# Rescheduling the first-block prologue: W1 load reductions, sign passes, mask counts, widening lead and early layer-1 steps

A Trainium2 kernel in Tile, reviewed for correctness before it was run.

## The reference

~~~python
import numpy as np
import jax
import jax.numpy as jnp
def _softmax(x, axis=-1):
    return jax.nn.softmax(x, axis=axis)
def _gelu(x):
    return jax.nn.gelu(x, approximate=True)
def _silu(x):
    return jax.nn.silu(x)
def _sigmoid(x):
    return jax.nn.sigmoid(x)
def _layernorm(x, axis=-1, eps=1e-05):
    m = jnp.mean(x, axis=axis, keepdims=True)
    v = jnp.var(x, axis=axis, keepdims=True)
    return (x - m) / jnp.sqrt(v + eps)
def _scatter_add(tgt, idx, src, axis=0):
    return tgt.at[idx].add(src)
def _segment_sum(src, seg, n):
    return jax.ops.segment_sum(src, seg, n)
kernel_name = 'mk_adaln_ffn_d1_seqx_r4_644fcb'
def setup_inputs(seed: int=0):
    np.random.seed(seed)
    _w = jnp.asarray
    def _rec_inputs():
        import jax
        import jax.numpy as jnp
        _rk = jax.random.key(seed)
        x = -7.109e-05 + 0.9999 * jax.random.normal(jax.random.fold_in(_rk, 1), (128, 64, 512), jnp.float32)
        _lenS = 64 - jax.random.randint(jax.random.fold_in(_rk, 7), (128,), 0, max(1, 64 // 4) + 1, jnp.int32)
        _lenS2 = 64 - jax.random.randint(jax.random.fold_in(_rk, 8), (128,), 0, max(1, 64 // 4) + 1, jnp.int32)
        itok_B_1_198 = jax.random.randint(jax.random.fold_in(_rk, 11), (128,), 1, 199, jnp.int32)
        return (x, itok_B_1_198)
    x, itok_B_1_198 = _rec_inputs()
    def _L0_cond_setup():
        import jax, jax.numpy as jnp
        import numpy as np
        B, C, T = (128, 64, 512)
        S, D = (200, 64)
        key = jax.random.key(seed)
        k1, k2, k3 = jax.random.split(key, 3)
        x = jax.random.normal(k1, (B, C, T), dtype=jnp.float32)
        conditions = jax.random.randint(k2, (B,), 0, S, dtype=jnp.int64)
        weights = jax.random.normal(k3, (S, C, D), dtype=jnp.float32) / jnp.sqrt(jnp.float32(C))
        return {'x': x, 'conditions': conditions, 'weights': weights}
    _L0_cond_all = _L0_cond_setup()
    _L0_cond_in = {k: v for k, v in _L0_cond_all.items() if k in ('weights',)}
    del _L0_cond_all
    def _L0_ffn_setup():
        import jax, jax.numpy as jnp
        import numpy as np
        THRESHOLD = 0.05
        ACT_BITS = 4
        QMAX = 2 ** (ACT_BITS - 1) - 1
        EPS = 1e-08
        def ternarize(W, threshold):
            absW = jnp.abs(W)
            delta = threshold * jnp.max(absW)
            mask = absW > delta
            n = jnp.maximum(jnp.sum(mask), 1)
            alpha = jnp.sum(jnp.where(mask, absW, 0.0)) / n
            Wt = alpha * jnp.sign(W) * mask
            return W + jax.lax.stop_gradient(Wt - W)
        def ternary_linear(x, W, b, threshold=THRESHOLD):
            Wq = ternarize(W, threshold)
            return jnp.einsum('bsd,hd->bsh', x, Wq) + b
        def fp4_activation(x):
            scale = jnp.max(jnp.abs(x)) / QMAX + EPS
            q = jnp.clip(jnp.round(x / scale), -QMAX, QMAX) * scale
            return x + jax.lax.stop_gradient(q - x)
        key = jax.random.key(seed)
        k1, k2, k3, k4, k5 = jax.random.split(key, 5)
        B, S, D, H = (2, 1024, 512, 2048)
        x = jax.random.normal(k1, (B, S, D), dtype=jnp.float32)
        W1 = jax.random.normal(k2, (H, D), dtype=jnp.float32) * (1.0 / np.sqrt(D))
        b1 = jax.random.normal(k3, (H,), dtype=jnp.float32) * 0.02
        W2 = jax.random.normal(k4, (D, H), dtype=jnp.float32) * (1.0 / np.sqrt(H))
        b2 = jax.random.normal(k5, (D,), dtype=jnp.float32) * 0.02
        return {'x': x, 'W1': W1, 'b1': b1, 'W2': W2, 'b2': b2}
    _L0_ffn_all = _L0_ffn_setup()
    _L0_ffn_in = {k: v for k, v in _L0_ffn_all.items() if k in ('W1', 'b1', 'W2', 'b2')}
    del _L0_ffn_all
    return {'x': x, 'itok_B_1_198': itok_B_1_198, 'L0_cond_weights': _L0_cond_in['weights'], 'L0_ffn_W1': _L0_ffn_in['W1'], 'L0_ffn_b1': _L0_ffn_in['b1'], 'L0_ffn_W2': _L0_ffn_in['W2'], 'L0_ffn_b2': _L0_ffn_in['b2']}
def reference(x, itok_B_1_198, L0_cond_weights, L0_ffn_W1, L0_ffn_b1, L0_ffn_W2, L0_ffn_b2):
    import jax
    import jax.numpy as jnp
    def _L0_cond_ref(x, conditions, weights):
        import jax, jax.numpy as jnp
        import numpy as np
        B, C, T = (128, 64, 512)
        S, D = (200, 64)
        w = weights[conditions]
        return jnp.einsum('bct,bcd->bdt', x, w)
    def _L0_ffn_ref(x, W1, b1, W2, b2):
        import jax, jax.numpy as jnp
        import numpy as np
        THRESHOLD = 0.05
        ACT_BITS = 4
        QMAX = 2 ** (ACT_BITS - 1) - 1
        EPS = 1e-08
        def ternarize(W, threshold):
            absW = jnp.abs(W)
            delta = threshold * jnp.max(absW)
            mask = absW > delta
            n = jnp.maximum(jnp.sum(mask), 1)
            alpha = jnp.sum(jnp.where(mask, absW, 0.0)) / n
            Wt = alpha * jnp.sign(W) * mask
            return W + jax.lax.stop_gradient(Wt - W)
        def ternary_linear(x, W, b, threshold=THRESHOLD):
            Wq = ternarize(W, threshold)
            return jnp.einsum('bsd,hd->bsh', x, Wq) + b
        def fp4_activation(x):
            scale = jnp.max(jnp.abs(x)) / QMAX + EPS
            q = jnp.clip(jnp.round(x / scale), -QMAX, QMAX) * scale
            return x + jax.lax.stop_gradient(q - x)
        h = ternary_linear(x, W1, b1)
        h = jax.nn.gelu(h, approximate=False)
        y = ternary_linear(h, W2, b2)
        return fp4_activation(y)
    x = x + _L0_ffn_ref(_L0_cond_ref(x, itok_B_1_198, L0_cond_weights), L0_ffn_W1, L0_ffn_b1, L0_ffn_W2, L0_ffn_b2)
    return x
_drawn_inputs = setup_inputs
def setup_inputs(seed=0):
    import zlib
    import numpy as np
    out = dict(_drawn_inputs(seed))
    spreads = {}
    factors = {}
    for name, (base, spread) in spreads.items():
        noise = np.random.default_rng([zlib.crc32(name.encode()), seed]).standard_normal(out[name].shape)
        drawn = base * np.exp(spread * noise) if base else spread * noise
        out[name] = jnp.asarray(drawn.astype(out[name].dtype))
    for name, factor in factors.items():
        out[name] = (out[name] * factor).astype(out[name].dtype)
    return out
~~~

## The kernel before

This version passed the check below.

Parts that the change does not touch are left out, as marked.

~~~python
from contextlib import ExitStack
import concourse.bass as bass
import concourse.tile as tile
from concourse import bass_isa, mybir
from concourse._compat import with_exitstack
from concourse.masks import make_identity
F32 = mybir.dt.float32
BF16 = mybir.dt.bfloat16
F32R = mybir.dt.float32r
F8 = mybir.dt.float8e4
F16 = mybir.dt.float16
I8 = mybir.dt.int8
I32 = mybir.dt.int32
AF = mybir.ActivationFunctionType
ALU = mybir.AluOpType
AX = mybir.AxisListType
PSUM = bass.MemoryType.PSUM
P = 128
THRESHOLD = 0.05
QMAX = 7.0
EPS = 1e-8
UP = 64.0
class InOrder:
    def __init__(self, tc, engine):
        self._tc, self._engine = tc, engine
    def __getattr__(self, name):
        make = getattr(self._engine, name)
        return lambda *args, **kw: self._tc.keep_in_program_order(make(*args, **kw))
@with_exitstack
def tile_cond_ternary_ffn(
# ... lines 31 to 33 left out
    conditions: bass.AP,
    weights: bass.AP,
    W1: bass.AP,
    b1: bass.AP,
    W2: bass.AP,
    b2: bass.AP,
    out: bass.AP,
):
    nc = tc.nc
    pe, act, dve, pool, sp = (
        InOrder(tc, e) for e in (nc.tensor, nc.scalar, nc.vector, nc.gpsimd, nc.sync)
    )
    B, C, T = x.shape
    S, _, D = weights.shape
    NT = T // P
    NH = W1.shape[1]
    assert 2 * C == P and 2 * D == P and C == D and W1.shape == (P, NH, NT, P)
    PAIRS = 4
    BLK = PAIRS * P
    NB = B // (2 * PAIRS)
    NG = 4
    GH = NH // NG
    WCH = GH * T
    LAG = 2
    SEVEN = range(2, 14)
    KNOWN = NB - 2
    AWAY = 2
    HALF = BLK // 2
    ADDED = [3, 4, 5, 6, 7, 12, 13, 14]
    const = ctx.enter_context(tc.tile_pool(name="const", bufs=1))
    big = ctx.enter_context(tc.tile_pool(name="big", bufs=20))
    gather = ctx.enter_context(tc.tile_pool(name="gather", bufs=1))
    half = ctx.enter_context(tc.tile_pool(name="half", bufs=8))
    quarter = ctx.enter_context(tc.tile_pool(name="quarter", bufs=4))
    ps_c = ctx.enter_context(tc.tile_pool(name="ps_c", bufs=2, space=PSUM))
    ps_h = ctx.enter_context(tc.tile_pool(name="ps_h", bufs=2, space=PSUM))
    ps_y = ctx.enter_context(tc.tile_pool(name="ps_y", bufs=1, space=PSUM))
    dram = ctx.enter_context(tc.tile_pool(name="dram", bufs=1, space=bass.MemoryType.DRAM))
    y_dram = [
        dram.tile([P, PAIRS, T], F32, tag=f"y{n}", name=f"y_dram_{n}") for n in range(NB - 1)
    ]
    x_blk = x.rearrange("(n j p) c t -> n (p c) j t", j=PAIRS, p=2)
    out_blk = out.rearrange("(n j p) c t -> n (p c) j t", j=PAIRS, p=2)
    def pair_of_pairs(h):
        return slice(h * PAIRS // 2, (h + 1) * PAIRS // 2)
    def load_x(n):
        xt = big.tile([P, PAIRS, T], F32, tag="big", name=f"xt_{n}")
        for h in range(2):
            js = pair_of_pairs(h)
            sp.dma_start(out=xt[:, js, :], in_=x_blk[n][:, js, :])
        return [xt[:, pair_of_pairs(h), :] for h in range(2)]
    def half_x(n, h):
        xt = half.tile([P, PAIRS // 2, T], F32, tag="half", name=f"xt_{n}_{h}")
        sp.dma_start(out=xt, in_=x_blk[n][:, pair_of_pairs(h), :])
        return xt
    def split_x(n):
        return [half_x(n, h) for h in range(2)]
    first = big.tile([P, 4, P], F32, tag="big", name="first")
    cond_i, cond_f, wrap = (first[:, i, : B // 2] for i in range(3))
    cond_i = cond_i.bitcast(I32)
    sp.dma_start(out=cond_i, in_=conditions)
    nat1, nat2 = [], []
    PIECES = [[slice(0, 2), slice(2, GH)]] * 3
    PIECES.append([slice(0, 2), slice(2, 3), slice(3, GH)])
    W1f = W1.rearrange("p k c h -> p k (c h)")
    for g in range(NG):
        w = big.tile([P, GH, T], F32, tag="big", name=f"nat1_{g}")
        for ks in PIECES[g]:
            sp.dma_start(out=w[:, ks, :], in_=W1f[:, g * GH :, :][:, ks, :])
        nat1.append(w)
    x_next = load_x(0)
    b1t = const.tile([P, NH], F32)
    sp.dma_start(out=b1t, in_=b1)
    for g in range(NG):
        w = big.tile([P, GH, T], F32, tag="big", name=f"nat2_{g}")
        sp.dma_start(out=w, in_=W2[:, g * GH : (g + 1) * GH, :])
        nat2.append(w)
    b2b = const.tile([P, T], F32)
    sp.dma_start(out=b2b, in_=b2.partition_broadcast(P))
    ones_b = const.tile([P, P], BF16)
    pool.memset(ones_b, 1.0)
    ident_f = const.tile([P, P], F32)
    make_identity(nc, ident_f)
    ones_f = const.tile([P, P], F32)
    pool.memset(ones_f, 1.0)
    unused = const.tile([P, 1], F32)
    act.activation(unused, ones_f[:, :1], AF.Gelu)
    chan = const.tile([P, 1], I32)
    for h in range(2):
        pool.iota(chan[h * C : (h + 1) * C, :], pattern=[[0, 1]], base=0, channel_multiplier=1)
    chan_f = const.tile([P, 1], F32)
    dve.tensor_copy(chan_f, chan)
    rows = const.tile([P, B // 2], I32)
    dve.tensor_copy(cond_f, cond_i)
    dve.tensor_scalar(wrap, cond_f, 0.0, float(S), ALU.is_lt, ALU.mult)
    dve.tensor_tensor(cond_f, cond_f, wrap, ALU.add)
    dve.tensor_scalar(cond_f, cond_f, 0.0, float(S - 1), ALU.max, ALU.min)
    dve.tensor_scalar(rows, cond_f, float(C), chan_f, ALU.mult, ALU.add)
    def half_of(h):
        return slice(h * C, (h + 1) * C)
    table = weights.rearrange("s c d -> (s c) d")
    diag = const.tile([P, PAIRS, P], F32)
    pool.memset(diag, 0.0)
    def fetch(n, j):
        pair = n * PAIRS + j
        if j == 0:
            gathered[n] = gather.tile([P, PAIRS, D], F32, tag="wg", name=f"wg_{n}")
        pool.indirect_dma_start(
            out=gathered[n][:, j, :],
            out_offset=None,
            in_=table,
            in_offset=bass.IndirectOffsetOnAxis(ap=rows[:, pair : pair + 1], axis=0),
        )
    def place(n, j):
        for h in range(2):
            out = diag[half_of(h), j, h * D : (h + 1) * D]
            pool.tensor_scalar(out, gathered[n][half_of(h), j, :], UP, None, ALU.mult)
    def place_all(n):
        for h in range(2):
            out = diag[half_of(h), :, h * D : (h + 1) * D]
            pool.tensor_scalar(out, gathered[n][half_of(h)], UP, None, ALU.mult)
    gathered = {}
    def parts(n):
        return [
            big.tile([P, NT, BLK], t, tag="big", name=f"x{k}_{n}")
            for k, t in enumerate((F32R, F16))
        ]
    def split(src, hi, lo, engine=dve):
        act.copy(hi, src)
        engine.tensor_tensor(lo, src, hi, ALU.subtract)
    def pair_of(xt, j):
        return xt[j // 2][:, j % 2, :]
    def mix(xp, j, pc):
        for c in range(NT):
            pe.matmul(
                out=pc[:, c, :],
                lhsT=xp[:, c * P : (c + 1) * P],
                rhs=diag[:, j, :],
                start=True,
                stop=True,
            )
    def condition(n, j, xp, two):
        pc = ps_c.tile([P, NT, P], F32, tag="pc", name=f"pc_{n}_{j}")
        mix(xp, j, pc)
        split(pc, *(t[:, :, j * P : (j + 1) * P] for t in two))
    def spread(top1, out, wide_top, space=ps_c, tag="pc"):
        dve.tensor_copy(wide_top, top1.to_broadcast([P, P]))
        tops = space.tile([P, P], F32, tag=tag, name=f"tops_{out.name}")
        pe.transpose(tops, wide_top, ident_f)
        return tops
    def thresholds(w, top, room):
        top1 = const.tile([P, 1], F32, name=f"top1_{w}")
        dve.tensor_reduce(top1, top, AX.X, ALU.max)
        delta = const.tile([P, 1], F32, name=f"delta_{w}")
        tops = spread(top1, delta, room)
        yield
        dve.tensor_reduce(delta, tops, AX.X, ALU.max)
        dve.tensor_scalar(delta, delta, THRESHOLD, None, ALU.mult)
        minus = const.tile([P, 1], F32, name=f"minus_{w}")
        dve.tensor_scalar(minus, delta, -1.0, None, ALU.mult)
        yield delta, minus
    def alpha_of(w, sums, count):
        dve.tensor_scalar(count, count, 1.0, None, ALU.max)
        dve.reciprocal(count, count)
        alpha = const.tile([P, 1], F32, name=f"alpha_{w}")
        dve.tensor_tensor(alpha, sums, count, ALU.mult)
        return alpha
    def flat(w):
        return w.rearrange("p a b -> p (a b)")
    signs = [big.tile([P, 2, WCH], BF16, tag="big", name=f"signs_{i}") for i in range(2)]
    masks = [big.tile([P, 2, WCH], BF16, tag="big", name=f"masks_{i}") for i in range(2)]
    terns = [big.tile([P, 2, WCH], BF16, tag="big", name=f"terns_{i}") for i in range(2)]
    junk = big.tile([P, 2, WCH], BF16, tag="big", name="junk")
    above = junk[:, 0, :]
    top_1 = const.tile([P, sum(map(len, PIECES))], F32)
    sums1 = const.tile([P, NG], F32)
    def group1(tiles, g):
        return tiles[g // 2][:, g % 2, :]
    def sign1(g, part=slice(0, WCH)):
        act.activation(group1(signs, g)[:, part], flat(nat1[g])[:, part], AF.Sign)
    parts1 = slice(0, WCH // 2), slice(WCH // 2, WCH)
    mags = nat1[: NG - 1]
    def abs1(g):
        if g == NG - 1:
            mags.append(big.tile([P, GH, T], F32, tag="big", name="mag"))
        act.activation(flat(mags[g]), flat(nat1[g]), AF.Abs)
    idle = ps_h.tile([P, T], F32, tag="ph", name="idle")
    pool.memset(above[:, :T], 1.0)
    for _ in range(44):
        pe.matmul(out=idle, lhsT=ones_b, rhs=above[:, :T], start=True, stop=True)
    for j in range(PAIRS):
        fetch(0, j)
    at = 0
    for g in range(NG):
        for ks in PIECES[g]:
            dve.tensor_reduce(
                top_1[:, at : at + 1],
                flat(nat1[g][:, ks, :]),
                AX.X,
                ALU.max,
                apply_absolute_value=True,
            )
            at += 1
        if g < NG - 1:
            for part in parts1:
                sign1(g, part)
            abs1(g)
    place_all(0)
    two_next = parts(0)
    pcs = []
    def mix0(j):
        home, tag = [(ps_c, "pc"), (ps_h, "ph"), (ps_y, "py0"), (ps_y, "py1")][j]
        pc = home.tile([P, NT, P], F32, tag=tag, name=f"pc_0_{j}")
        mix(pair_of(x_next, j), j, pc)
        pcs.append(pc)
    def hi0(j):
        act.copy(two_next[0][:, :, j * P : (j + 1) * P], pcs[j])
    def lo0(j):
        part = slice(j * P, (j + 1) * P)
        dve.tensor_tensor(
            two_next[1][:, :, part], pcs[j], two_next[0][:, :, part], ALU.subtract
        )
    find = thresholds("w1", top_1, first[:, 3, :P])
    next(find)
    delta1, minus1 = next(find)
    for j in range(PAIRS):
        mix0(j)
    hi0(0)
    hi0(1)
    def mask1(g, part=slice(0, WCH)):
        dve.tensor_scalar(
            group1(masks, g)[:, part], flat(mags[g])[:, part], delta1, None, ALU.is_gt
        )
    def signed1(g, part=slice(0, WCH)):
        dve.tensor_tensor(
            group1(terns, g)[:, part],
            group1(masks, g)[:, part],
            group1(signs, g)[:, part],
            ALU.mult,
        )
    def count1(g):
        for i in range(WCH // P):
            pe.matmul(
                out=number,
                lhsT=group1(masks, g)[:, i * P : (i + 1) * P],
                rhs=ones_b[:, :1],
                start=(g == 0 and i == 0),
                stop=(g == NG - 1 and i == WCH // P - 1),
                skip_group_check=True,
            )
    def above1(g):
        act.activation(
            above, flat(mags[g]), AF.Relu, bias=minus1, accum_out=sums1[:, g : g + 1]
        )
    wf1 = [half.tile([P, 2, NT, P], F32R, tag="half", name=f"wf1_{i}") for i in range(2)]
    w1f = [wf1[i // 2][:, i % 2] for i in range(4)]
    cond = {0: two_next}
    hidden = {}
    wide1 = {}
    wide2 = {}
    ypsum = {}
    ys = []
    ymax = const.tile([P, NB, PAIRS], F32)
    alpha = {}
    def widen1(n, hc):
        if n == 0:
            w = w1f[hc % 4]
            g, i = divmod(hc, GH)
            pool.tensor_copy(flat(w), group1(terns, g)[:, i * T : (i + 1) * T])
        else:
            w = w1f[hc % 2]
            pool.tensor_copy(flat(w), w1t[:, hc])
        wide1[n, hc] = w
    def widen2(n, hc):
        if n == 0 and hc < NH - LAG:
            w = w2f[hc % 4]
        elif n == NB - 1:
            if not w2f_last:
                t = half.tile([P, 2, T], F32R, tag="half", name="wf2_last")
                w2f_last.extend(w2f[:2] + [t[:, 0, :], t[:, 1, :], flat(w1f[2])])
            w = w2f_last[hc % 5]
        else:
            w = w2f[hc % 2]
        if n == 0 and hc < NH - LAG:
            g, i = divmod(hc, GH)
            pool.tensor_copy(w, group1(terns2, g)[:, i * T : (i + 1) * T])
        else:
            pool.tensor_copy(w, w2t[:, hc])
        wide2[n, hc] = w
    w2f_last = []
    halves = slice(0, HALF), slice(HALF, BLK)
    def layer1(n, hc, ph):
        for k in range(2):
            w = wide1[n, hc] if k == 0 else w1t[:, hc].rearrange("p (c h) -> p c h", c=NT)
            for c in range(NT):
                pe.matmul(
                    out=ph,
                    lhsT=w[:, c, :],
                    rhs=cond[n][k][:, c, :],
                    start=(c == 0 and k == 0),
                    stop=(c == NT - 1 and k == 1),
                )
    def layer1_0(n, hc, ph, part=slice(0, BLK), between={}):
        g, i = divmod(hc, GH)
        narrow = group1(terns, g)[:, i * T : (i + 1) * T].rearrange("p (c h) -> p c h", c=NT)
        for k in range(2):
            w = narrow if k else wide1[n, hc]
            for c in range(NT):
                between.get((k, c), lambda: None)()
                pe.matmul(
                    out=ph,
                    lhsT=w[:, c, :],
                    rhs=cond[n][k][:, c, part],
                    start=(c == 0 and k == 0),
                    stop=(c == NT - 1 and k == 1),
                )
    def bend(n, hc, ph, two, hf, engine=dve):
        act.activation(hf, ph, AF.Gelu, bias=b1t[:, hc : hc + 1], scale=alpha[1])
        if n > 0:
            up(two[0], hf)
            open_low[n, hc] = lambda: rest(two, hf)
        elif engine is None:
            act.copy(two[0], hf)
            open_low[n, hc] = lambda: dve.tensor_tensor(two[1], hf, two[0], ALU.subtract)
        else:
            split(hf, *two, engine)
        hidden[n, hc] = two
    open_low = {}
    def two_of(n, hc):
        if hc % 4 == 0 and n == NB - 1 and hc == 12:
            low_parts.append(half.tile([P, 4, BLK], F16, tag="half", name="low_last"))
            t = half.tile([P, 2, BLK], F32R, tag="half", name="high_last")
            high_last.extend(t[:, i, :] for i in range(2))
        if not low_parts:
            low_parts.append(half.tile([P, 4, BLK], F16, tag="half", name="low_parts"))
        if n == NB - 1 and hc >= 14:
            high = high_last[hc - 14]
        else:
            high = quarter.tile([P, BLK], F32R, tag="quarter", name=f"h_{n}_{hc}")
        return high, low_parts[-1][:, hc % 4, :]
    low_parts, high_last = [], []
    def up(high, h):
        act.activation(high, h, AF.Copy, scale=UP)
    def rest(two, h):
        dve.scalar_tensor_tensor(two[1], h, UP, two[0], ALU.mult, ALU.subtract)
    def low(n, hc):
        open_low.pop((n, hc), lambda: None)()
    def layer2(n, hc, js=range(PAIRS), ks=(1, 0), ends=None):
        two = hidden[n, hc]
        w = wide2[n, hc], wide2[n, hc] if n == 0 else w2t[:, hc]
        begins, ends = ks[0], ks[-1] if ends is None else ends
        if n not in ypsum:
            ypsum[n] = [
                ps_y.tile([P, T], F32, tag=f"py{j}", name=f"py{j}_{n}") for j in range(PAIRS)
            ]
        for k in ks:
            for j in js:
                pe.matmul(
# ... lines 392 to 394 left out
                    start=(hc == 0 and k == begins and ends != begins),
                    stop=(hc == NH - 1 and k == ends),
                    skip_group_check=True,
                )
    def both_layer2(n, hc):
        if n == 0 or hc in (0, NH - 1):
            layer2(n, hc, (0, 1), (1, 0))
            layer2(n, hc, (2, 3), (0, 1))
        else:
            layer2(n, hc)
    def result(n, j):
        if j == 0:
            ys.append(big.tile([P, PAIRS, T], F32, tag="big", name=f"y{n}"))
# ... lines 408 to 416 left out
    rings = [half.tile([P, 2, BLK], F32, tag="half", name=f"ring_{i}") for i in range(5)]
    ring = [t[:, i, :] for t in rings for i in range(2)]
    ring += [quarter.tile([P, BLK], F32, tag="quarter", name=f"ring_{i}") for i in (10, 11)]
    def early(hc, between={}):
        slot = (hc + 4) % 6
        if slot < 2:
            ph = ps_h.tile([P, BLK], F32, tag="ph", name=f"ph_0_{hc}")
        else:
            ph = ps_y.tile([P, BLK], F32, tag=f"py{slot - 2}", name=f"ph_0_{hc}")
        for part in halves if hc == 0 else [slice(0, BLK)]:
            layer1_0(0, hc, ph[:, part], part, between)
        waiting[hc] = ph
    def early_bend(hc):
        if hc % 2 == 0:
            pairs0[hc // 2] = big.tile([P, 2, 2, BLK], F32R, tag="big", name=f"h_{hc}")
        two = [pairs0[hc // 2][:, hc % 2, k, :] for k in range(2)]
        on_pool = hc in (0, 2, 4, 6)
        bend(0, hc, waiting.pop(hc), two, ring[hc % len(ring)], pool if on_pool else None)
    def alpha_1():
        count = const.tile([P, 1], F32, name="count1")
        dve.tensor_copy(count, number)
        yield
        all_of = ps_c.tile([P, 1], F32, tag="pc", name="all1")
        pe.matmul(out=all_of, lhsT=ones_f, rhs=count, start=True, stop=True)
        dve.tensor_scalar(count, all_of, 1.0, None, ALU.max)
        dve.reciprocal(count, count)
        yield
        total = ps_c.tile([P, NG], F32, tag="pc", name="total1")
        pe.matmul(out=total, lhsT=ones_f, rhs=sums1, start=True, stop=True)
        kept = const.tile([P, 1], F32, name="kept1")
        dve.tensor_reduce(kept, total, AX.X, ALU.add)
        alpha[0] = const.tile([P, 1], F32, name="alpha_w1")
        dve.tensor_scalar(alpha[0], kept, count, delta1, ALU.mult, ALU.add)
        alpha[1] = without_up(0)
    def without_up(i):
        a = const.tile([P, 1], F32, name=f"alpha_up_{i}")
        dve.tensor_scalar(a, alpha[i], 1.0 / UP, None, ALU.mult)
        return a
    top_2 = const.tile([P, NG], F32)
    delta = []
    sums2 = const.tile([P, 2, NG], F32)
    terns2 = []
    def group2(g):
        return group1(terns2, g)
    def largest2(g):
        dve.tensor_reduce(
            top_2[:, g : g + 1], flat(nat2[g]), AX.X, ALU.max, apply_absolute_value=True
        )
    def signed2(g):
        delta2, minus2 = delta
        below = junk[:, g % 2, :]
        if g % 2 == 0:
            terns2.append(big.tile([P, 2, WCH], BF16, tag="big", name=f"terns2_{g}"))
        dve.tensor_scalar(below, flat(nat2[g]), minus2, None, ALU.is_lt)
        dve.scalar_tensor_tensor(
            group2(g), flat(nat2[g]), delta2, below, ALU.is_gt, ALU.subtract
        )
    def count2(g):
        act.activation(
            group1(masks, 2 + g % 2), group2(g), AF.Square, accum_out=sums2[:, 1, g : g + 1]
        )
    def sum2(g):
        dve.tensor_tensor_reduce(
            out=flat(nat2[g]),
            in0=flat(nat2[g]),
            in1=group2(g),
            scale=1.0,
            scalar=0.0,
            op0=ALU.mult,
            op1=ALU.add,
            accum_out=sums2[:, 0, g : g + 1],
        )
    def alpha_2():
        total = ps_c.tile([P, 2, NG], F32, tag="pc", name="total2")
        pe.matmul(
            out=total.rearrange("p a g -> p (a g)"),
            lhsT=ones_f,
            rhs=sums2.rearrange("p a g -> p (a g)"),
            start=True,
            stop=True,
        )
        both = const.tile([P, 2], F32, name="both2")
        dve.tensor_reduce(both, total, AX.X, ALU.add)
        alpha[2] = alpha_of("w2", both[:, 0:1], both[:, 1:2])
        alpha[3] = without_up(2)
    mask1(0, parts1[0])
    signed1(0, parts1[0])
    widen1(0, 0)
    widen1(0, 1)
    for j in range(2):
        fetch(1, j)
    lo0(0)
    lo0(1)
    hi0(2)
    hi0(3)
    lo0(2)
    lo0(3)
    early(0)
    early(1)
    mask1(0, parts1[1])
    signed1(0, parts1[1])
    widen1(0, 2)
    widen1(0, 3)
    abs1(3)
    for g in range(NG):
        above1(g)
    early(2)
    number = ps_c.tile([P, 1], F32, tag="pc", name="number")
    count1(0)
    mask1(1)
    signed1(1)
    widen1(0, 4)
    early(3)
    count1(1)
    mask1(2)
    mask1(3)
    signed1(2)
    widen1(0, 5)
    for j in range(2, PAIRS):
        fetch(1, j)
    widen1(0, 6)
    early(4, {(1, 0): lambda: count1(2), (1, 2): lambda: count1(3)})
    find = alpha_1()
    next(find)
    early(5, {(0, 2): lambda: next(find), (1, 2): lambda: next(find, None)})
    widen1(0, 7)
    early_bend(0)
    early_bend(1)
    wf2 = half.tile([P, 2, T], F32R, tag="half", name="wf2")
    w2f = [wf2[:, i, :] for i in range(2)]
    w2f += [quarter.tile([P, T], F32R, tag="quarter", name=f"wf2_{i}") for i in (2, 3)]
    find = thresholds("w2", top_2, above.bitcast(F32)[:, :P])
    def behind(hc):
        if hc == 6:
            largest2(0)
        if 6 <= hc < 6 + NG - 1:
            largest2(hc - 5)
        if hc == 7:
            sign1(3)
        if hc == 8:
            place_all(1)
        if hc == 9:
            signed1(3)
        if hc == 11:
            delta.extend(next(find))
            signed2(0)
        if hc == 12:
            for i in (1, 3):
                low(0, i)
            signed2(1)
        if hc in (13, 14):
            widen2(0, hc - 13)
    for hc in range(6, NH):
        early(hc, {(1, 2): lambda: next(find)} if hc == 11 else {})
        if hc + 2 < NH:
            widen1(0, hc + 2)
        early_bend(hc - 4)
        behind(hc)
    for hc in range(NH - 4, NH):
        early_bend(hc)
    for hc in (5, 7, 8, 9):
        low(0, hc)
    w1t = big.tile([P, NH, T], F8, tag="big", name="w1t")
    x_next = load_x(1)
    def kept(t, g, tiles):
        act.copy(flat(t[:, g * GH : (g + 1) * GH]), group1(tiles, g), saturate=False)
    for hc in range(NH - LAG):
        if hc + 2 < NH - LAG:
            widen2(0, hc + 2)
        both_layer2(0, hc)
        if hc == 0:
            signed2(2)
        if hc == 1:
            for i in range(10, NH):
                low(0, i)
        if hc < NG:
            kept(w1t, hc, terns)
        if hc == 3:
            signed2(3)
        if hc == 4:
            two_next = parts(1)
            w2t = big.tile([P, NH, T], F8, tag="big", name="w2t")
        if hc in (4, 6, 8, 9):
            g = {4: 0, 6: 1, 8: 2, 9: 3}[hc]
            count2(g)
            kept(w2t, g, terns2)
        if hc in (5, 7, 9, 11):
            j = (hc - 5) // 2
            condition(1, j, pair_of(x_next, j), two_next)
            for g in {7: [0, 1], 9: [2], 11: [3]}.get(hc, []):
                sum2(g)
    cond[1] = two_next
    x_next, two_next = [], []
    hf = ring[:2]
    widen1(1, 0)
    widen2(0, NH - LAG)
    w1p = w1t.rearrange("p (k two) m -> p k two m", two=2)
    a11, a12 = w1p[:, :, 0, : 2 * P], w1p[:, :, 0, 2 * P :]
    a21, a22 = w1p[:, :, 1, : 2 * P], w1p[:, :, 1, 2 * P :]
    extra = {}
    def sums_of(k):
        if not sums:
            for i in range(2):
                sums.append(half.tile([P, NH // 4, 4, 2 * P], F8, tag="half", name=f"sums_{i}"))
        return [sums[k // 4][:, k % 4, i] for i in range(4)]
    sums = []
    def add_weights(k, part):
        s0, s1, s2, s3 = sums_of(k)
        if part == 0:
            pool.tensor_tensor(s0, a21[:, k], a22[:, k], ALU.add, saturate=False)
            pool.tensor_tensor(s3, a11[:, k], a21[:, k], ALU.subtract, saturate=False)
        else:
            dve.tensor_tensor(s1, s0, a11[:, k], ALU.subtract, saturate=False)
            dve.tensor_tensor(s2, a12[:, k], s1, ALU.subtract, saturate=False)
    def widen7(k, g):
        s0, _, _, s3 = sums_of(k)
        if g == 0:
            pool.tensor_copy(flat(w1f[0]), w1t[:, 2 * k])
        elif g == 1:
            pool.tensor_copy(flat(w1f[1][:, :2]), s0)
            pool.tensor_copy(flat(w1f[1][:, 2:]), a22[:, k])
        elif g == 2:
            pool.tensor_copy(flat(w1f[2]), flat(sums[k // 4][:, k % 4, 1:3]))
        else:
            pool.tensor_copy(flat(w1f[3][:, :2]), s3)
    def parts7(n):
        return (
            big.tile([P, 6, HALF], F32R, tag="big", name=f"xb_{n}"),
            big.tile([P, 8, HALF], F32R, tag="big", name=f"xt_{n}"),
            big.tile([P, 14, HALF], F16, tag="big", name=f"xl_{n}"),
        )
    def condition7(n, j, xp, two):
        xb, xt, xl = two
        cols = slice(j * C, (j + 1) * C)
        pc = ps_c.tile([P, NT, P], F32, tag="pc", name=f"pc_{n}_{j}")
        mix(xp, j, pc)
        t = xp.rearrange("p (a c d) -> p a c d", a=4, c=2)
        b12 = t[:, 3]
        act.copy(b12, pc[:, :2, C:])
        act.copy(xb[:, :4, cols], pc[:, :, :C])
        act.copy(xb[:, 4:, cols], pc[:, 2:, C:])
        dve.tensor_tensor(t[:, 0], b12, pc[:, :2, :C], ALU.subtract)
        dve.tensor_tensor(t[:, 2], pc[:, 2:, C:], b12, ALU.subtract)
# ... lines 660 to 664 left out
        hi, lo = xt[:, :, cols], xl[:, 6:, cols]
        return lambda: act.copy(hi, t8), lambda: dve.tensor_tensor(lo, t8, hi, ALU.subtract)
    def quarter_x(n, j):
        sp.dma_start(out=extra["x"][:, j % 2, :], in_=x_blk[n][:, j, :])
# ... lines 669 to 678 left out
    def seven(n, k, behind, before):
# ... lines 680 to 697 left out
        def gelu7(i, h):
            act.activation(h, h, AF.Gelu, bias=b1t[:, 2 * k + i : 2 * k + i + 1], scale=alpha[1])
        def high7(i, h):
            hc = 2 * k + i
            hidden[n, hc] = two = two_of(n, hc)
            up(two[0], h)
            open_low[n, hc] = lambda: rest(two, h)
        ha, hb = hf[0], hf[1]
        ha_2, hb_2 = tokens(ha), tokens(hb)
# ... lines 707 to 710 left out
        product(x, w11, b11, 1, last=True)
        act.copy(ha_2[:, 0], turned(x))
        product(p5, u0, t1, 1, last=True)
        product(p4, w22, t4, 1, last=True)
        act.copy(hb_2, z.rearrange("p (h j d) -> p h j d", h=2, j=PAIRS))
        behind(1)
        product(y, w12, b21, 1, first=True)
# ... lines 718 to 720 left out
        product(x, u1, t2, 1, last=True)
        act.copy(ha_2[:, 1], turned(x))
        behind(2)
        product(p5, u2, b22, 1)
# ... lines 725 to 745 left out
        behind(6)
    steps = [(n, hc) for n in range(NB) for hc in range(NH)]
    top_known = const.tile([P, 1], F32, name="top_known")
    scale = const.tile([P, 1], F32, name="scale")
    inverse = const.tile([P, 1], F32, name="inverse")
# ... lines 751 to 758 left out
    def fetch_x(n):
        xs[n] = load_x(n)
        if n < AWAY:
            t = big.tile([P, PAIRS, T], F32, tag="big", name=f"y_back_{n}")
# ... lines 763 to 768 left out
    def quantize(i):
        y = flat(y_of(*units[i]))
        act.activation(steps_in(y), y, AF.Identity, scale=inverse)
    def add_x(i):
        n, h = units[i]
        x = flat(xs[n][h])
        dve.scalar_tensor_tensor(
            x, steps_in(flat(y_of(n, h))), scale, x, ALU.mult, ALU.add
        )
    def store(i):
# ... lines 779 to 800 left out
    def eight(s):
        n, hc = steps[s]
        if s + 1 < len(steps):
            ahead = steps[s + 1]
            if ahead[0] not in SEVEN:
                widen1(*ahead)
            else:
                widen7(0, 0)
        for c in {NH - 2: (NH - 3, NH - 2, NH - 1), NH - 1: ()}.get(
            hc if n == NB - 1 else None, [s + 1 - LAG - n * NH]
        ):
            widen2(*steps[n * NH + c])
        if s == len(steps) - 1:
            pool.drain()
        if n + 1 < NB:
            if hc == 0:
                if n + 1 == SEVEN[0]:
                    extra["x"] = half.tile([P, 2, T], F32, tag="half", name="x_quarters")
# ... lines 819 to 829 left out
        if n == SEVEN[0] - 1:
            for part in range(2):
                if hc - part in ADDED:
                    add_weights(ADDED.index(hc - part), part)
            if hc == NH - 2:
                widen7(0, 2)
                widen7(0, 3)
        two = two_of(n, hc)
        ph = ps_h.tile([P, BLK], F32, tag="ph", name=f"ph_{n}_{hc}")
# ... lines 839 to 843 left out
        if n + 1 < NB and 8 <= hc < 8 + PAIRS:
            j = hc - 8
            if n + 1 in SEVEN:
                for part in condition7(n + 1, j, extra["x"][:, j % 2, :], two_next[-1]):
                    part()
                if j + 2 < PAIRS:
                    quarter_x(n + 1, j + 2)
# ... lines 851 to 859 left out
        if s == len(steps) - 1:
            low(n, hc)
            return
        if s == NH + 1:
            alpha_2()
        behind = None if n == NB - 1 and hc in (11, 14) else s - LAG - (n == NB - 1 and hc > 11)
        if behind is not None:
            both_layer2(*steps[behind])
            if steps[behind][1] == NH - 1:
                for j in range(PAIRS):
                    result(n - 1, j)
# ... lines 871 to 879 left out
    def widened(top, name):
        top1 = const.tile([P, 1], F32, name=f"top1_{name}")
# ... lines 882 to 884 left out
    def largest_of(wide, out, space, tag):
        tops = space.tile([P, P], F32, tag=tag, name=f"tops_{out.name}")
        pe.transpose(tops, wide, ident_f)
        dve.tensor_reduce(out, tops, AX.X, ALU.max)
    def pair(n, k):
        s = n * NH + 2 * k
        ahead = (k + 1) % (NH // 2)
        leaves = ahead == 0 and n + 1 not in SEVEN
        before = steps[s - 2], steps[s - 1]
# ... lines 894 to 896 left out
        def behind(i):
# ... lines 898 to 905 left out
            if i == 2:
                if parting:
                    parting[0][0]()
                if leaves:
                    widen1(n + 1, 0)
                else:
                    widen7(ahead, 0)
# ... lines 913 to 944 left out
        seven(n, k, behind, before)
    s = NH
    parting = []
    while s < len(steps):
        n, hc = steps[s]
        if n in SEVEN:
            if s == SEVEN[0] * NH:
                extra["xy"] = [ps_h.tile([P, BLK], F32, tag="ph", name=f"xy_{i}") for i in range(2)]
                extra["z"] = ps_c.tile([P, BLK], F32, tag="pc", name="z")
# ... lines 954 to 959 left out
    res = xs[n]
    quant = flat(diag).bitcast(I8).rearrange("p (k t) -> p k t", k=PAIRS)
    last = big.tile([P, PAIRS, T], F32, tag="big", name="y_last")
    def last_x(j):
# ... lines 964 to 966 left out
    while done[1] < len(units):
        advance(1, True)
    late = range(NH - 5, NH)
    tail = [(0, hc, k) for k in (1, 0) for hc in late[:4]] + [(1, late[0], 0)]
    tail += [(0, late[4], k) for k in (0, 1)] + [(1, hc, 1) for hc in late]
    tail += [(1, hc, 0) for hc in late[1:]]
    tail += [(j, hc, k) for j, ks in ((2, (0, 1)), (3, (1, 0))) for k in ks for hc in late]
    for i, (j, hc, k) in enumerate(tail):
# ... lines 975 to 979 left out
        dve.scalar_tensor_tensor(y, ypsum[n][j], alpha[3], b2b, ALU.mult, ALU.add)
        act.activation(quant[:, j, :], y, AF.Identity, scale=inverse)
        dve.tensor_reduce(
            ymax[:, n, j : j + 1], y, AX.X, ALU.max, apply_absolute_value=True
# ... lines 984 to 987 left out
    top_rest = const.tile([P, 1], F32, name="top_rest")
    largest_of(wide, top_rest, ps_h, "ph")
    larger = const.tile([P, 1], I32, name="larger")
# ... lines 991 to 997 left out
    with tc.If(again):
        dve.tensor_tensor(top_rest, top_rest, top_known, ALU.max)
        steps_of(scale, inverse, top_rest)
        for n in range(NB):
            xt = load_x(n)
            yt = last
            if n < NB - 1:
                yt = big.tile([P, PAIRS, T], F32, tag="big", name=f"again_{n}")
                sp.dma_start(out=yt, in_=y_dram[n])
            for j in range(PAIRS):
                y = yt[:, j, :]
                act.activation(quant[:, j, :], y, AF.Identity, scale=inverse)
                dve.scalar_tensor_tensor(
                    xt[j // 2][:, j % 2, :],
# ... lines 1012 to 1019 left out
_INS = [
# ... lines 1021 to 1028 left out
LAID_OUT = {
    "itok_B_1_198": lambda a: a.reshape(-1, 2).T.repeat(P // 2, axis=0),
    "L0_ffn_W1": lambda a: a.reshape(-1, P, a.shape[1] // P, P).transpose(3, 0, 2, 1),
    "L0_ffn_b1": lambda a: a.reshape(-1, P).T,
    "L0_ffn_W2": lambda a: a.reshape(a.shape[0], -1, P).transpose(2, 1, 0),
}
def kernel(**inputs):
# ... lines 1036 to 1040 left out
    for name in _INS:
        a = np.ascontiguousarray(LAID_OUT.get(name, np.asarray)(np.asarray(inputs[name])))
        arrays[f"in_{name}"] = a
        args.append(
            nc.dram_tensor(
# ... lines 1046 to 1049 left out
    args.append(nc.dram_tensor("out_0", shape, F32, kind="ExternalOutput").ap())
# ... lines 1051 to 1055 left out
~~~

## The change

The change tightens the prologue in which W1 is ternarised while the first token block starts layer 1. It reduces the first two W1 groups in one piece each, takes signs in one activation per group, and adds a few idle matmuls at the start. The mask counts of groups 1 to 3 are gathered after `early(3)`, and the alpha computation moves from step 5 into step 4. The widened W1 copies are made three steps ahead instead of two, so that PE waits less for Pool, and the placement of the next block's condition weights moves later.

~~~diff
--- before.py
+++ after.py
@@ -92,9 +92,9 @@
     cond_i, cond_f, wrap = (first[:, i, : B // 2] for i in range(3))
     cond_i = cond_i.bitcast(I32)
     sp.dma_start(out=cond_i, in_=conditions)
     nat1, nat2 = [], []
-    PIECES = [[slice(0, 2), slice(2, GH)]] * 3
+    PIECES = [[slice(0, GH)], [slice(0, GH)], [slice(0, 2), slice(2, GH)]]
     PIECES.append([slice(0, 2), slice(2, 3), slice(3, GH)])
     W1f = W1.rearrange("p k c h -> p k (c h)")
     for g in range(NG):
         w = big.tile([P, GH, T], F32, tag="big", name=f"nat1_{g}")
@@ -208,19 +208,18 @@
     top_1 = const.tile([P, sum(map(len, PIECES))], F32)
     sums1 = const.tile([P, NG], F32)
     def group1(tiles, g):
         return tiles[g // 2][:, g % 2, :]
-    def sign1(g, part=slice(0, WCH)):
-        act.activation(group1(signs, g)[:, part], flat(nat1[g])[:, part], AF.Sign)
-    parts1 = slice(0, WCH // 2), slice(WCH // 2, WCH)
+    def sign1(g):
+        act.activation(group1(signs, g), flat(nat1[g]), AF.Sign)
     mags = nat1[: NG - 1]
     def abs1(g):
         if g == NG - 1:
             mags.append(big.tile([P, GH, T], F32, tag="big", name="mag"))
         act.activation(flat(mags[g]), flat(nat1[g]), AF.Abs)
     idle = ps_h.tile([P, T], F32, tag="ph", name="idle")
     pool.memset(above[:, :T], 1.0)
-    for _ in range(44):
+    for _ in range(48):
         pe.matmul(out=idle, lhsT=ones_b, rhs=above[:, :T], start=True, stop=True)
     for j in range(PAIRS):
         fetch(0, j)
     at = 0
@@ -234,10 +233,9 @@
                 apply_absolute_value=True,
             )
             at += 1
         if g < NG - 1:
-            for part in parts1:
-                sign1(g, part)
+            sign1(g)
             abs1(g)
     place_all(0)
     two_next = parts(0)
     pcs = []
@@ -284,8 +282,9 @@
     def above1(g):
         act.activation(
             above, flat(mags[g]), AF.Relu, bias=minus1, accum_out=sums1[:, g : g + 1]
         )
+    parts1 = slice(0, WCH // 2), slice(WCH // 2, WCH)
     wf1 = [half.tile([P, 2, NT, P], F32R, tag="half", name=f"wf1_{i}") for i in range(2)]
     w1f = [wf1[i // 2][:, i % 2] for i in range(4)]
     cond = {0: two_next}
     hidden = {}
@@ -519,28 +518,30 @@
     widen1(0, 3)
     abs1(3)
     for g in range(NG):
         above1(g)
-    early(2)
     number = ps_c.tile([P, 1], F32, tag="pc", name="number")
     count1(0)
+    early(2)
     mask1(1)
     signed1(1)
     widen1(0, 4)
     early(3)
-    count1(1)
     mask1(2)
     mask1(3)
     signed1(2)
     widen1(0, 5)
     for j in range(2, PAIRS):
         fetch(1, j)
     widen1(0, 6)
-    early(4, {(1, 0): lambda: count1(2), (1, 2): lambda: count1(3)})
+    for g in range(1, NG):
+        count1(g)
     find = alpha_1()
     next(find)
-    early(5, {(0, 2): lambda: next(find), (1, 2): lambda: next(find, None)})
+    early(4, {(1, 0): lambda: next(find), (1, 2): lambda: next(find, None)})
     widen1(0, 7)
+    early(5)
+    widen1(0, 8)
     early_bend(0)
     early_bend(1)
     wf2 = half.tile([P, 2, T], F32R, tag="half", name="wf2")
     w2f = [wf2[:, i, :] for i in range(2)]
@@ -552,9 +553,9 @@
         if 6 <= hc < 6 + NG - 1:
             largest2(hc - 5)
         if hc == 7:
             sign1(3)
-        if hc == 8:
+        if hc == 12:
             place_all(1)
         if hc == 9:
             signed1(3)
         if hc == 11:
@@ -566,11 +567,11 @@
             signed2(1)
         if hc in (13, 14):
             widen2(0, hc - 13)
     for hc in range(6, NH):
-        early(hc, {(1, 2): lambda: next(find)} if hc == 11 else {})
-        if hc + 2 < NH:
-            widen1(0, hc + 2)
+        early(hc, {(1, 0): lambda: next(find)} if hc == 11 else {})
+        if hc + 3 < NH:
+            widen1(0, hc + 3)
         early_bend(hc - 4)
         behind(hc)
     for hc in range(NH - 4, NH):
         early_bend(hc)
~~~

## The check

The check is the build for the chip, then a run in the instruction-level simulator with its race detector on. The run must end, and the outputs must be finite and agree with the reference within bounds. The ways it can end:

A. it passes
B. a data race: two accesses to the same memory (SBUF, PSUM or DRAM) that nothing orders, a PSUM bank conflict among them
C. a semaphore race: a wait that different increments can meet, or an increment or clear that is not ordered with a wait and can change what the wait sees
D. deadlock or hang: instructions wait on each other for ever, whether the build finds the cycle, the simulator stops, or the run times out
E. NaN or inf turns up in an output or on the way
F. wrong values: finite, but they differ from the reference by more than the check allows
G. a read of memory that was never written or still holds another tile's data, or an access out of bounds
H. the build refuses the kernel: no space, an operand or instruction that the hardware rules do not allow, or a check of the builder such as low-precision accumulation
I. the chip stops the program with an error

## The review, before the run

Sizes: NH = 16, NG = 4, GH = 4, T = 512, WCH = 2048. Each engine is held in program order by `InOrder`. Dependencies come from the order in which the code makes its accesses.

**Reductions.** `PIECES` now has lengths 1, 1, 2, 3. `top_1` is sized by `sum(map(len, PIECES))` = 7, and `at` runs 0 to 6, so every column is written before `thresholds` reads it. The slices cover 0:4 in every group. Safe.

**Signs.** `sign1(g)` covers the whole group. `parts1` is now defined after `above1`, but its remaining uses (`mask1(0, parts1[0])` and later) follow. Safe.

**Count bank.** `number` is started by `count1(0)` and stopped by group 3. `early(2)` and `early(3)` run in between but write `ph` banks, so they do not clear its bits. `mask1(1..3)` all precede the new `for g in range(1, NG)`. The first `next(find)` copies `number` after the last count. Safe.

**Alpha.** `early(4, …)` advances `alpha_1` at (1,0) and (1,2), once each, because only hc 0 has two halves. `alpha[1]` exists before `early_bend(0)`. `all1` and `total1` need `pc` slots. These come free through `lo0(0)` and the copy of `number`, both earlier on DVE. No cycle.

**PSUM slots of the early steps.** The `(hc + 4) % 6` mapping is unchanged. `early(6)` reuses `py2` after `early_bend(0)`, and `early(8)` reuses `ph` after `early_bend(2)`, made at hc 6. No deadlock.

**w1f reuse.** The new lead writes `w1f[(hc + 3) % 4]` after `early(hc)`. Its last reader was `early(hc - 1)`, made earlier, so WAR is tracked. Steps 0 to 15 are each widened once. Safe as a destination.

**Source of the widening: the least trusted place.** `widen1(0, hc)` reads `group1(terns, g)` with `g, i = divmod(hc, GH)`.
- Steps 4 to 7 need `signed1(1)`, and steps 8 to 11 need `signed1(2)`. Both precede their readers.
- Steps 12 to 15 need `signed1(3)`, which is made only in `behind(9)`.
- The loop order is `early(hc)`, `widen1(0, hc + 3)`, `early_bend(hc - 4)`, `behind(hc)`.
- At hc = 9, `widen1(0, 12)` comes first and reads `terns[1][:, 1, 0:512]`. Only afterwards does `behind(9)` run `signed1(3)`, the sole writer of that half.
- With the old lead of 2, step 12 was widened at hc = 10, one trip after `signed1(3)`.

Tile cannot repair this. With no earlier write of those bytes there is no RAW edge. It sees the Pool read first and makes the DVE write wait for it (WAR), so the wrong order is enforced and no race is reported. `signed1(2)` has already written the other half of `terns_1`, so the tile has a slot; the half being read does not hold its data.

By first write, `terns_1` is the twentieth tile of the 20 `big` slots. In a fresh slot those bytes are never-written NaN. In a recycled slot they can belong to an earlier tile and the read is refused. If NaN were let through, `early(12)` would use it as the k = 0 weights and all of `ph_0_12` would be NaN; layer 2 would then spread it through block 0.

Steps 13 to 15 are widened at hc 10 to 12, after `signed1(3)`, and are fine.

**place_all(1) at hc 12.** `fetch(1, ·)` is complete in the code, the `diag` readers of block 0 are earlier, and `condition(1, …)` comes later. Safe.

**W2 thresholds.** `largest2(0..3)` are made by hc 8. The generator is advanced inside `early(11)` and again in `behind(11)`. Moving the call from (1,2) to (1,0) is harmless.

The fault is a read of unwritten tile bytes. The main alternative is that it is reported as the NaN it carries.

A 3%, B 2%, C 1%, D 2%, E 32%, F 3%, G 55%, H 1%, I 1%.

Forecast: G.

## The result

The version read memory that it had not written, or went out of bounds.

~~~text
RuntimeError: Attempt to read data for sbuf tensor terns_1_153 (id: 31) accessed memory that's uninitialized
~~~

## The repair

A later version passed the same check. Against the failing version:

~~~diff
--- before.py
+++ after.py
@@ -550,19 +550,19 @@
     def behind(hc):
         if hc == 6:
             largest2(0)
         if 6 <= hc < 6 + NG - 1:
             largest2(hc - 5)
         if hc == 7:
             sign1(3)
         if hc == 12:
             place_all(1)
-        if hc == 9:
+        if hc == 8:
             signed1(3)
         if hc == 11:
             delta.extend(next(find))
             signed2(0)
         if hc == 12:
             for i in (1, 3):
                 low(0, i)
             signed2(1)
         if hc in (13, 14):
~~~

## Why

The fault is an order of code. The lookahead of the widening loop was raised by one, and the producer of the last W1 group stayed where it was.

**The lines.** After the change the loop reads:

`early(hc, {(1, 0): lambda: next(find)} if hc == 11 else {})`
`if hc + 3 < NH:` / `widen1(0, hc + 3)`
`early_bend(hc - 4)`
`behind(hc)`

`widen1(0, hc)` takes `g, i = divmod(hc, GH)` with `GH` = 4 and copies 512 columns of `group1(terns, g)` on Pool. Step 12 gives `g` = 3, `i` = 0. Since `group1` returns `tiles[g // 2][:, g % 2, :]`, the source is columns 0 to 511 of `terns[1][:, 1, :]`.

The only writer of that half is `signed1(3)`. In the failing version it is called from `behind` under `if hc == 9:`.

**The order of events.**
- Trip hc = 9 makes `early(9)`, then `widen1(0, 12)`, then `early_bend(5)`, then `behind(9)`, which calls `signed1(3)`.
- The read therefore stands before the write in the code. No earlier write of those bytes exists for the read to wait on. The write is placed after the read, as a write after a read.
- The race detector has nothing to report, because the two accesses are ordered, only the wrong way round.

Before the change the lookahead was 2, so step 12 was widened on trip 10, one trip after `signed1(3)`.

**Why the message says uninitialized.** `signed1(2)` writes `terns[1][:, 0, :]` before the loop, so the tile already has its slot. Counted by first write, the `big` tiles are:
- `first`, four `nat1`, `xt_0` and four `nat2`: 10;
- `junk`, two `signs`, `x0_0`, `masks_0`, `terns_0`, `x1_0`, `mag`, `masks_1`: 19;
- `terns_1`: the twentieth of `bufs=20`.

Tiles such as `first` and `xt_0` have had their last use in the code by then and may have given their slots back. In a fresh slot or a recycled one, the second half has not been written as part of `terns_1`. The tool names `terns_1_153` and says "accessed memory that's uninitialized", which fits.

No other read of that half comes first. Steps 8 to 11 read the other half. `early(12)`, which also reads group 3 through `narrow`, is made on trip 12, and `kept(w1t, 3, terns)` comes after the loop.

**The repair.** Its one changed line moves `signed1(3)` from `if hc == 9:` to `if hc == 8:`. The write now comes at the end of trip 8 and `widen1(0, 12)` in the middle of trip 9. Its own inputs are ready: `mask1(3)` precedes the loop, and `sign1(3)` is made on trip 7.

This cures the fault. The copy on Pool now has a real producer to wait for and reads the ternary weights. Nothing is zeroed or suppressed, and the later version passed the same check.

The repair leaves the rest of the change as it was: the pieces of the reductions, the single sign pass per group, 48 idle matmuls, the moved counts and alpha steps, and `place_all(1)` at hc 12. None of these had to change. Going back to a lookahead of 2 should also remove the fault (not run).

**Not settled.** The message gives no instruction and no byte range, and does not say whether the slot was fresh or recycled. That the reader was `widen1(0, 12)` follows from the code, not from the tool text.

## On a chip

Yes: by the code, Pool would copy whatever bytes SBUF held into the widened weights of step 12, and `early(12)` would multiply the k = 0 half of block 0's input by them, so the values would in general be wrong or not finite, with nothing in the printed code to stop the run. The order of the read before the write is fixed by the code, so this would not depend on timing; no chip run is shown.

## The review in hindsight

The review forecast G and was right. The step that decided it was writing out trip 9 in code order: `widen1(0, 12)` first, `behind(9)` with `signed1(3)` afterwards, compared with trip 10 under the old lead. Mapping step 12 through `divmod` and `group1` to the second half of `terns_1` named the tile that the tool then reported.

The review counted `terns_1` as the twentieth of 20 slots and also considered what happens "In a recycled slot". It kept 32% on E, for the case that never-written bytes would be let through as NaN. The run shows that this read was refused; it does not show whether the slot was fresh or recycled.

## What to carry to other kernels

When a prefetch or widening loop is given a longer lead, recompute for every index the trip on which its source is written, including sources written in chunks by a helper called later in the same trip. A lead that grows by one can cross exactly one producer, here the first step of the last group, while all other steps stay correct. Automatic dependency tracking orders accesses as the code makes them, so a read placed before its only write is kept in that order, and the race detector may stay silent. A tile being partly written gives its slot, not the contents of its other half.
